# A change to a kernel

A Trainium2 kernel in raw Bass. Each change is traced through the code before it is run; then its result is given, and at the end why.

## The inputs

The reference program's inputs, by name, type and shape:

~~~text
L0_attn_X: float32 [2, 2048, 512]
L0_attn_ln_g: float32 [512]
L0_attn_ln_b: float32 [512]
L0_attn_Wq: float32 [512, 512]
L0_attn_bq: float32 [512]
L0_attn_Wk: float32 [512, 512]
L0_attn_bk: float32 [512]
L0_attn_Wv: float32 [512, 512]
L0_attn_bv: float32 [512]
L0_attn_Wo: float32 [512, 512]
L0_attn_bo: float32 [512]
L0_ffn_gate_up_packed: int32 [2816, 64]
L0_ffn_gate_up_scales: float16 [4, 2816]
L0_ffn_down_packed: int32 [512, 176]
L0_ffn_down_scales: float16 [11, 512]
~~~

## The kernel

This version passes the check below. Parts that the changes do not touch are left out, as marked.

~~~python
import concourse.bass as bass
import concourse.mybir as mybir
F32 = mybir.dt.float32
F32R = mybir.dt.float32r
F16 = mybir.dt.float16
BF16 = mybir.dt.bfloat16
I32 = mybir.dt.int32
U16 = mybir.dt.uint16
ALU = mybir.AluOpType
ACT = mybir.ActivationFunctionType
AX = mybir.AxisListType
B, S, D, H, DH = 2, 2048, 512, 16, 32
T = B * S
I = 1408
IC = I // 128
KC = D // 128
NT = T // 512
SC = float(1.0 / (32.0 ** 0.5))
NEG = -1.0e30
XS = 256.0
BASE = 16512
C0 = 7936
WD0 = C0 + 45056
A0 = C0 + 90112
X0 = A0 + 45056
H0 = X0 + 32768
XB0 = H0 + 20480
XR0 = XB0 + 8192
QS0 = A0
KP0 = C0 + 65536
LAG = 9
NE = 4
class Signal:
    def __init__(self, nc, name, step=1):
        self.sem, self.step, self.n, self.turn = nc.alloc_semaphore(name), step, 0, {}
    def up(self, key=None):
        self.n += self.step
        if key is not None:
            self.turn[key] = self.n
        return self.sem, self.step
    def at(self, key):
        return self.sem, self.turn.get(key, 0)
    def now(self):
        return self.sem, self.n
    def mark(self, key):
        self.turn[key] = self.n
class Ring:
    def __init__(self, banks):
        self.banks, self.took, self.place = banks, [], {}
    def take(self, key):
        if key not in self.place:
            self.place[key] = len(self.took)
            self.took.append(key)
        n = self.place[key]
        return self.banks[n % len(self.banks)], self.took[n - len(self.banks)] if n >= len(self.banks) else None
    def of(self, key):
        return self.banks[self.place[key] % len(self.banks)]
class Eng:
    def __init__(self, e):
        self.e, self.seen = e, {}
    def wait_ge(self, sem, value):
        if self.e is not None:
            assert value > 0, sem.name
            if self.seen.get(sem.name, 0) < value:
                self.seen[sem.name] = value
                self.e.wait_ge(sem, value)
    def then_inc(self, sem, value):
        return self
    def matmul(self, *a, **k):
        return self.e.matmul(*a, **k) if self.e else self
    def transpose(self, *a, **k):
        return self.e.transpose(*a, **k) if self.e else self
    def activation(self, *a, **k):
        return self.e.activation(*a, **k) if self.e else self
    def tensor_tensor(self, *a, **k):
        return self.e.tensor_tensor(*a, **k) if self.e else self
    def tensor_scalar(self, *a, **k):
        return self.e.tensor_scalar(*a, **k) if self.e else self
    def scalar_tensor_tensor(self, *a, **k):
        return self.e.scalar_tensor_tensor(*a, **k) if self.e else self
    def tensor_copy(self, *a, **k):
        return self.e.tensor_copy(*a, **k) if self.e else self
    def reduce_max(self, *a, **k):
        return self.e.reduce_max(*a, **k) if self.e else self
    def reciprocal(self, *a, **k):
        return self.e.reciprocal(*a, **k) if self.e else self
    def bn_stats(self, *a, **k):
        return self.e.bn_stats(*a, **k) if self.e else self
    def bn_aggr(self, *a, **k):
        return self.e.bn_aggr(*a, **k) if self.e else self
    def memset(self, *a, **k):
        return self.e.memset(*a, **k) if self.e else self
    def affine_select(self, *a, **k):
        return self.e.affine_select(*a, **k) if self.e else self
    def block_transpose(self, *a):
        return self.e.transpose(*a) if self.e else self
    def dma_start(self, *a, **k):
        return self.e.dma_start(*a, **k) if self.e else self
class Prog:
    def __init__(self, nc, a):
        self.nc, self.a, self.nuid = nc, a, 0
        self.xa = nc.dram_tensor("xa", [T, D], F32).ap()
        self.xc = nc.dram_tensor("xc", [T, D], F32).ap()
        self.dg = nc.dram_tensor("dg", [IC, 128, 1024], F16).ap()
        self.dd = nc.dram_tensor("dd", [IC, 128, 2 * D], F32).ap()
        self.dk = nc.dram_tensor("dk", [32, 4 * S], F16).ap()
        bank = [nc.alloc_psum_tensor(f"ps{i}", [128, 512], F32) for i in range(2)]
        pair = [nc.alloc_psum_tensor(f"pp{i}", [128, 2, 512], F32) for i in range(3)]
        self.b = [bank[0][:, :], bank[1][:, :]] + [pair[i][:, n, :] for i in range(3) for n in range(2)]
        self.signals = []
        self.constants()
# ... lines 112 to 118 left out
        self.out = Out(self)
    def at(self, shape, dt, off):
        self.nuid += 1
        return self.nc.alloc_sbuf_tensor_at(f"sb{self.nuid}", list(shape), dt, offset=BASE + off)
    def sign(self, name, step=1):
        s = Signal(self.nc, name, step)
        self.signals.append(s)
        return s
    def constants(self):
        o = 0
        def take(shape, dt, size):
            nonlocal o
            t = self.at(shape, dt, o)
            o += (size + 31) // 32 * 32
            return t
# ... lines 134 to 138 left out
        self.ones = take([128, 32], F32, 128)
# ... lines 140 to 146 left out
        self.bias = take([128, 4, 4], F32, 64)
        self.bvb = take([128, 512], F32, 2048)
        self.bob = take([128, 512], F32, 2048)
        self.sg = take([128, 22, 4], F32, 352)
        self.sd = take([128, 4, 11], F32, 176)
        self.junk = take([128, 512], BF16, 1024)
        assert o <= C0
    def ffn_memory(self):
        self.wg = self.at([128, IC, KC, 2, 128], F16, C0 + 22528)
        self.wd = self.at([128, IC, 2, D], F32R, WD0)
        self.x1 = [self.at([128, KC, 512], F16, X0 + 8192 * i) for i in range(2)]
        self.x2 = [self.at([128, KC, 512], F16, X0 + 8192 * i + 4096) for i in range(2)]
        self.acc = [[self.at([128, 512], F32, A0 + 6144 * u + 2048 * i) for i in range(3)] for u in range(2)]
        self.tmp = [self.at([128, 512], F32, A0 + 12288 + 2048 * i) for i in range(2)]
        self.ysb = [self.at([128, 512], F32, A0 + 16384 + 2048 * i) for i in range(4)]
        self.h1 = [self.at([128, 512], F32R, H0 + 2048 * i) for i in range(3)]
        self.h2 = [self.at([128, 512], F32R, H0 + 6144 + 2048 * i) for i in range(3)]
        self.sil = [self.at([128, 512], F32, H0 + 12288 + 2048 * i) for i in range(2)]
        self.h = [self.at([128, 512], F32, H0 + 16384 + 2048 * i) for i in range(2)]
        self.xb = [self.at([128, 512], F32, XB0 + 2048 * i) for i in range(4)]
        self.xr = [self.at([128, 512], F32, XR0 + 2048 * i) for i in range(4)]
        self.marks = self.at([32, 4, 512], F16, H0)
        self.rows = self.at([16, 128], F32, XR0 + 7168)
        o = X0 + 16384
        self.pk = self.at([128, IC, 192], I32, o)
        self.vv = self.at([128, 4, 768], U16, o + 8448)
        self.w32 = [self.at([128, 4, 128], F32, XR0 + 2048 * i) for i in range(2)]
        self.t1 = [self.at([128, 384], U16, XR0 + 4096 + 1536 * i) for i in range(2)]
        self.sc16 = self.at([11, 2816 + 512], F16, A0 + 24576 + 13312)
        self.sc32 = self.at([11, 2816 + 512], F32, A0 + 24576)
    def attention_memory(self):
        self.qs = self.at([128, 4, 2, S], F16, QS0)
        self.ks = self.at([128, 4, 2, S], F16, C0)
        self.v = self.at([128, 16, D], F32, C0 + 32768)
        o = QS0 + 32768
        self.kp = [self.at([128, 4, S], F16, KP0), self.at([128, 4, S], F16, o)]
        self.qp = [self.at([128, 4, S], F16, o + 65536 - 49152 * i) for i in range(2)]
        self.avn = self.qs[:, :, :, :].rearrange("p g a s -> p g (a s)").bitcast(F32)
def rsqrt_dve(e, p, out, x, scale, eps, mult, w, done=None, key=None):
    V = p.V
    v, g, t = w[:, 0, :], w[:, 1, :], w[:, 2, :]
    e.wait_ge(*V.now())
    e.tensor_scalar(v, x, scale / mult ** 2, eps / mult ** 2, ALU.mult, ALU.add).then_inc(*V.up())
    yield
    e.wait_ge(*V.now())
    e.tensor_scalar(t.bitcast(I32), v.bitcast(I32), 1, None, ALU.logical_shift_right).then_inc(*V.up())
    yield
    e.wait_ge(*V.now())
# ... lines 195 to 207 left out
def norm_dve(e, p, ready, done, key, scale=1.0, eps=1e-5):
    V = p.V
    st, mv, rs, w = p.st, p.mv, p.rs, p.w4
    for tb in range(4):
# ... lines 212 to 219 left out
    for tb in range(4):
# ... lines 221 to 242 left out
        self.ring, self.Y = Ring(p.b[0:4]), p.b[4:8]
# ... lines 244 to 271 left out
        for tt in range(NT):
# ... lines 273 to 318 left out
    def norm_v(self, tt):
        return [("stat", tt, tb) for tb in range(4)] + [("isd", tt)] * 13
    def norm_a(self, tt):
        return [("apply", tt, tb) for tb in range(4)]
    def gated(self, n):
        return (self.last_h if n == NT * IC - 1 else self.h_made).at(n)
    def split(self, n):
        return (self.last_h2 if n == NT * IC - 1 else self.h2_made).at(n)
    def wide(self, m):
        return (self.scaled if m % 3 == 2 else self.widened).at(m)
    def final(self, tt):
        return self.ph == 1 and tt == NT - 1
    def finish_a(self, tt):
        return [("square", tt, tb) for tb in range(4)]
    def finish_v(self, tt):
        return [("rms", tt)] * 12
    def finish_y(self, tt):
        return [("last", tt, tb) for tb in range(4)]
    def slots(self, tt):
        out = {}
        def place(events, quarters, counts):
            events = list(events)
            for at, k in zip(quarters, counts):
                out.setdefault(at, []).extend(events[:k])
                events = events[k:]
            assert not events
        def v(*chunks):
            return [(i, c) for i in chunks for c in (0, 1)]
        def a(*chunks):
            return [(i, c) for i in chunks for c in (2, 3)]
# ... lines 349 to 361 left out
    def evacuated(self, tt, i, c, u):
        by = self.ev_act if c == 0 or (c == 1 and u == 1) else self.ev_dve
        return by.at((tt, i, c, u))
    def bank_free(self, key):
        what, *at = key
        if what == "group":
            return self.evacuated(*at)
        if what == "turn":
            return self.x2_made.at(tuple(at))
        i, part = divmod(at[0], 3)
        return self.w_kept.at(at[0]) if part < 2 else self.wl_kept.at(i)
    def acc_ready(self, n, c, u):
        tt, i = divmod(n, IC)
        if c == 2 and u == 1:
            return self.added.at(n)
        return self.evacuated(tt, i, c - 1, u) if not (c == 1 and u == 1) else self.ev_act.at((tt, i, 0, 1))
def ffn_pe(e, p, f):
    ring = f.ring
    for what, *at in f.plan:
# ... lines 381 to 428 left out
        elif what == "down":
# ... lines 430 to 436 left out
            if i == 0 and tt == 0:
                e.wait_ge(*(f.vec_kept.at(0) if f.deq else p.out.y_made.at((1, 15))))
            if f.deq:
                e.wait_ge(*f.wl_kept.at(i))
# ... lines 441 to 443 left out
            e.matmul(y, h1[:, c], p.wd[:, i, 1, :], start=False, stop=False)
            e.matmul(y, h2[:, c], p.wd[:, i, 0, :], start=False, stop=i == IC - 1).then_inc(*f.down_done.up((n, tb)))
def widen_act(e, p, f, m):
    i, part = divmod(m, 3)
    if part == 2:
        return
    o = 384 * (i % 2) + 128 * part
    e.wait_ge(p.V.sem, f.decoded.turn.get(i, 0))
    if m >= 2:
        e.wait_ge(*f.w_turned.at(m - 2))
    e.activation(p.w32[m % 2][:, :, :].rearrange("p g (q b) -> p g q b", b=4),
                 p.vv[:, :, o:o + 128].bitcast(F16).rearrange("p b (g q) -> p g q b", g=4), ACT.Copy,
                 scale=16384.0).then_inc(*f.widened.up(m))
def ffn_act(e, p, f, plan):
    for what, *at in plan:
        if what == "scales":
            e.wait_ge(*f.sc_in.at("all"))
            e.activation(p.sc32[0:4, 0:2816], p.sc16[0:4, 0:2816], ACT.Copy).then_inc(*f.sc_wide.up(0))
            e.activation(p.sc32[0:11, 2816:3328], p.sc16[0:11, 2816:3328], ACT.Copy, scale=16384.0).then_inc(
                *f.sc_wide.up(1))
            e.wait_ge(*f.sc_turned.at(0))
            e.activation(p.sg[:, :, :].rearrange("p a b -> p (a b)"), p.b[4][:, 0:88], ACT.Copy,
                         scale=1.0 / XS).then_inc(
                *f.sc_kept.up(0))
            e.wait_ge(*f.sc_turned.at(1))
            e.activation(p.sd[:, :, :].rearrange("p a b -> p (a b)"), p.b[5][:, 0:44], ACT.Copy).then_inc(
                *f.sc_kept.up(1))
        elif what == "turn":
            tt, c = at
            e.wait_ge(*f.turned.at((tt, c)))
            if tt >= 2 and c == 0:
                e.wait_ge(*f.gu_done.at((tt - 2, IC - 1, KC - 1, 1)))
            e.activation(p.x1[tt % 2][:, c, :], f.ring.of(("turn", tt, c)), ACT.Copy, scale=XS).then_inc(
                *f.x1_made.up((tt, c)))
        elif what == "scaled":
            widen_act(e, p, f, at[0])
        elif what == "weight":
# ... lines 481 to 483 left out
            if part < 2:
                e.activation(p.wg[:, IC - 1 - i, :, part, :], bank.rearrange("p (g o) -> p g o", g=4), ACT.Copy).then_inc(
                    *f.w_kept.up(at[0]))
            else:
                e.activation(p.wd[:, i, 0, :], bank, ACT.Copy).then_inc(*f.w_kept.up(at[0]))
            if at[0] + 2 < 3 * IC:
                widen_act(e, p, f, at[0] + 2)
# ... lines 491 to 586 left out
def ffn_dve(e, p, f, plan, gens):
    V = p.V
    for what, *at in plan:
# ... lines 590 to 606 left out
        elif what == "turn":
# ... lines 608 to 611 left out
            e.scalar_tensor_tensor(p.x2[tt % 2][:, c, :], f.ring.of(("turn", tt, c)), XS, p.x1[tt % 2][:, c, :],
                                   ALU.mult, ALU.subtract).then_inc(*f.x2_made.up((tt, c)))
        elif what == "weight":
            i, part = divmod(at[0], 3)
            if part == 2:
                e.wait_ge(*f.w_kept.at(at[0]))
                e.tensor_tensor(p.wd[:, i, 1, :], f.ring.of(("weight", at[0])), p.wd[:, i, 0, :],
                                ALU.subtract).then_inc(*f.wl_kept.up(i))
        elif what == "vectors":
            e.wait_ge(*f.vec_turned.at(0))
            e.tensor_copy(p.bias[:, :, :].rearrange("p a b -> p (a b)"), p.b[7][:, 0:16]).then_inc(*f.vec_kept.up(0))
            e.wait_ge(*f.vec_kept.now())
            e.tensor_scalar(p.bias[:, 2, :], p.bias[:, 2, :], SC, None, ALU.mult).then_inc(*f.vec_kept.up(1))
        elif what == "evac":
            tt, i, c, u = at
            n = tt * IC + i
            if c == 0 or (c == 1 and u == 1):
                continue
            a = p.acc[u][n % 3][:, :]
            e.wait_ge(*f.gu_done.at((tt, i, c, u)))
            if f.deq:
                e.wait_ge(*f.sc_kept.at(0))
            e.wait_ge(*f.acc_ready(n, c, u))
            e.scalar_tensor_tensor(a, f.ring.of(("group", *at)), p.sg[:, IC * u + i, c:c + 1], a, ALU.mult,
                                   ALU.add).then_inc(*f.ev_dve.up((tt, i, c, u)))
        elif what == "settle":
            if f.ph == 1:
                for q in range(4):
                    e.wait_ge(*p.out.stored[q].at((1, 3)))
        elif what == "silu":
# ... lines 642 to 644 left out
            elif n == NT * IC - 1:
                e.wait_ge(*f.silu_done.at(n))
                e.wait_ge(*f.ev_dve.at((NT - 1, IC - 1, 3, 1)))
                e.wait_ge(*f.h2_made.at(n - 2))
                e.tensor_tensor(p.h[n % 2][:, :], p.sil[n % 2][:, :], p.acc[1][n % 3][:, :], ALU.mult).then_inc(
                    *f.last_h.up(n))
        elif what == "h2" and at[0] == NT * IC - 1:
# ... lines 652 to 675 left out
def isd_dve(e, p, f, tt):
    yield from rsqrt_dve(e, p, p.rs[:, :], p.mv[:, :, 1], 1.0, 1e-5, 1.0, p.w4)
    e.wait_ge(*p.V.now())
    e.scalar_tensor_tensor(p.w4[:, 0, :], p.mv[:, :, 0], -1.0, p.rs[:, :], ALU.mult, ALU.mult).then_inc(*f.isd_made.up(tt))
    yield
def gate_dve(e, p, f, n):
    e.wait_ge(*f.silu_done.at(n))
    e.wait_ge(*f.ev_dve.at((n // IC, n % IC, 3, 1)))
    if n >= 2:
        e.wait_ge(*f.h2_made.at(n - 2))
    e.tensor_tensor(p.h[n % 2][:, :], p.sil[n % 2][:, :], p.acc[1][n % 3][:, :], ALU.mult).then_inc(*f.h_made.up(n))
def constants_pool(e, p):
    c = p.set_signals
    e.memset(p.idf[:, :], 0.0).then_inc(*c.up("i0"))
    e.memset(p.mS[:, :], 0.0).then_inc(*c.up("s0"))
    e.memset(p.mT[:, :], 0.0).then_inc(*c.up("t0"))
    e.memset(p.ones[:, :], 1.0).then_inc(*c.up())
    e.wait_ge(*c.at("i0"))
    e.affine_select(out=p.idf[:, :], in_=p.idf[:, :], compare_op=ALU.not_equal, fill=1.0, base=0,
                    pattern=[[-1, 128]], channel_multiplier=1).then_inc(*c.up("identity"))
    e.wait_ge(*c.at("s0"))
    e.affine_select(out=p.mS[:, :], in_=p.mS[:, :], compare_op=ALU.is_ge, fill=NEG, base=0,
                    pattern=[[-1, 128]], channel_multiplier=1).then_inc(*c.up())
# ... lines 699 to 705 left out
    for s in range(2):
        e.wait_ge(*c.now())
        e.affine_select(out=p.marks[:, :, :], in_=p.marks[:, :, :], compare_op=ALU.not_equal, fill=1.0,
                        base=-4 * s, pattern=[[-1, 4], [0, 512]], channel_multiplier=1).then_inc(*c.up("marks"))
def halves(f, n):
    if f.deq and n < IC:
        return (slice(0, 256), (n, "half")), (slice(256, 512), n)
    return (slice(0, 512), n),
def ffn_pool(e, p, f, plan):
    for what, *at in plan:
# ... lines 716 to 744 left out
        elif what == "silu":
            n = at[0]
            if not (f.deq and n < IC) and n < NT * IC - 1:
# ... lines 748 to 751 left out
                if n == IC:
                    e.wait_ge(*f.h_made.at(n - 1))
                e.tensor_tensor(p.h[n % 2][:, :], p.sil[n % 2][:, :], p.acc[1][n % 3][:, :], ALU.mult).then_inc(
                    *f.h_made.up(n))
        elif what == "last" and at[0] < NT - 1:
# ... lines 757 to 759 left out
            e.wait_ge(*f.res_in.at(tt))
            e.tensor_tensor(x, x, p.ysb[tb][:, :], ALU.add).then_inc(*f.x_out.up((tt, tb)))
        elif what == "h2" and at[0] < NT * IC - 1:
            n = at[0]
            e.wait_ge(*f.h1_made.at(n))
            if n >= 3:
                e.wait_ge(*f.down_done.at((n - 3, 3)))
            for x, key in halves(f, n):
                e.tensor_tensor(p.h2[n % 3][:, x], p.h[n % 2][:, x], p.h1[n % 3][:, x], ALU.subtract).then_inc(
                    *f.h2_made.up(key))
def weight_pieces(p, i):
    return ((p.wg[:, IC - 1 - i, :, :, :].rearrange("p a b c -> p (a b c)"), p.dg[i]),
            (p.wd[:, i, :, :].rearrange("p a b -> p (a b)").bitcast(F32), p.dd[i]))
def ffn_load_sp(e, p, f, tt):
    if tt >= 1:
        e.wait_ge(*f.turned.at((tt - 1, KC - 1)))
    if f.ph == 1:
        e.wait_ge(*p.out.stored[tt % 4].at((tt // 4, 3)))
    for tb in range(4):
        e.dma_start(p.xb[tb][:, :], f.src[tt, tb]).then_inc(*f.x_in.up(tt))
def first_sp(e, p, f):
    a = p.a
    ffn_load_sp(e, p, f, 0)
    e.dma_start(p.sc16[0:4, 0:2816], a["L0_ffn_gate_up_scales"]).then_inc(*f.sc_in.up())
    e.dma_start(p.sc16[0:11, 2816:3328], a["L0_ffn_down_scales"]).then_inc(*f.sc_in.up("all"))
    gu = a["L0_ffn_gate_up_packed"].rearrange("(u i p) w -> u p i w", u=2, p=128)
    for u in range(2):
# ... lines 787 to 790 left out
    for n, name in enumerate(("ln_g", "ln_b", "bq", "bk")):
        e.dma_start(p.rows[4 * n:4 * n + 4, :], a[f"L0_attn_{name}"].rearrange("(c p) -> c p", p=128)).then_inc(
            *f.vec_in.up())
    e.dma_start(p.bvb[:, :], a["L0_attn_bv"].partition_broadcast(128)).then_inc(*f.vec_in.up())
    e.dma_start(p.bob[:, :], a["L0_attn_bo"].partition_broadcast(128)).then_inc(*f.vec_in.up("all"))
    e.wait_ge(*p.set_signals.at("marks"))
# ... lines 797 to 832 left out
class Qkv:
    def __init__(self, p):
        self.p = p
        self.raw = [[p.at([128, KC, D], F32, o) for o in raw]
                    for raw in ((A0 + 24576, A0 + 32768, A0 + 65536), (C0 + 24576, C0, XR0))]
        o = QS0 + 32768
        self.wh = [p.at([128, KC, D], F32R, o + 16384 * i) for i in range(3)]
        self.wl = [p.at([128, KC, D], F32R, o + 16384 * i + 8192) for i in range(3)]
        self.wh[2], self.wl[2] = self.wl[2], self.wh[2]
        self.xnt = [p.at([128, 512], F32, KP0 + 16384 + 2048 * i) for i in range(2)]
        self.q32 = [p.at([128, 512], F32, KP0 + 20480 + 2048 * i) for i in range(2)]
        xo = [KP0, o + 49152]
        self.xh = [p.at([128, KC, 512], F32R, xo[i]) for i in range(2)]
        self.xl = [p.at([128, KC, 512], F32R, xo[i] + 8192) for i in range(2)]
        self.x_in = p.sign("q_x_in", 16)
        self.w_in = [p.sign(f"q_w_in{n}", 16) for n in range(3)]
        names = ("normed", "turned", "xnt_made", "xh_made", "xl_made", "wh_made", "wl_made", "proj_done", "q_wide",
                 "q_hi", "q_lo", "v_made")
        (self.normed, self.turned, self.xnt_made, self.xh_made, self.xl_made, self.wh_made, self.wl_made,
         self.proj_done, self.q_wide, self.q_hi, self.q_lo, self.v_made) = (p.sign("q_" + x) for x in names)
        self.src = p.xa.rearrange("(b n t p) d -> b n t p d", b=B, t=4, p=128)
        self.ring = [Ring(p.b[2:8]) for _ in range(B)]
    def load_sp(self, e, b, tt):
        p = self.p
        e.wait_ge(*p.f[0].stored.at(4 * b + tt))
        if tt:
            e.wait_ge(*self.turned.at((b, tt - 1, 3)))
        for tb in range(4):
            e.dma_start(p.xb[tb][:, :], self.src[b, tt, tb]).then_inc(*self.x_in.up((b, tt)))
    def weight_sp(self, e, b, n):
        w = self.p.a["L0_attn_" + ("Wq", "Wk", "Wv")[n]].rearrange("(c p) n -> p c n", p=128)
        e.dma_start(self.raw[b][n][:, :, :], w).then_inc(*self.w_in[n].up(b))
    def norm(self, e, b, tt):
        yield from norm_dve(e, self.p, self.x_in.at((b, tt)), self.normed, (b, tt), 1.0 + 1e-5, 1e-10)
    def order(self, b):
        f = self.p.f[0]
        tail = (f.finish_a(NT - 1), f.finish_v(NT - 1), f.finish_y(NT - 1)) if b == 0 else ([], [], [])
        yield "turn", 0, 0
        yield "turn", 0, 1
        yield "split", 1, 0
        yield "turn", 0, 2
        yield "turn", 0, 3
        yield "split", 0, 0
        yield "load", 1
        yield "split", 1, 1
        yield "split", 0, 1
        yield "split", 1, 2
        yield "split", 1, 3
        yield "split", 0, 2
        yield "split", 0, 3
        if b == 0:
            yield from (("split", 2, c) for c in range(KC))
        yield from (("tail", x) for x in tail[0])
        if b == 0:
            yield from [("norm", 1)] * 8
        beside = {1: [("tail", x) for x in tail[1] + tail[2]] + [("norm", 1)] * 8}
        if b:
            beside.update({4: [("split", 2, 0), ("split", 2, 1)], 5: [("split", 2, 2)], 6: [("split", 2, 3)]})
        for tt in range(4):
            norms = 24 if tt < 3 else 0
            if tt == 3:
                yield "stack", 0
            for g in range(8 if tt < 3 else 2):
                yield "features", tt, g // 2, 1 - g % 2
                if tt == 0:
                    yield from beside.get(g, ())
                    norms -= (8 if b else 16) if g == 1 else 0
                for _ in range(4):
                    if norms:
                        norms -= 1
                        yield "norm", tt + 1
            if tt < 3:
                for tb in range(4):
                    yield "values", tt, tb
                    yield "turn", tt + 1, tb
            if tt < 2:
                yield "load", tt + 2
    def bank_free(self, b, key):
        what, *at = key
        if what == "features":
            return self.q_wide.at((b, *at))
        return self.v_made.at((b, *at))
def qkv_project(e, p, b, tt, key, lh, ll, rh, rl):
    q = p.qkv
    bank, before = q.ring[b].take(key)
# ... lines 918 to 928 left out
def values_pe(e, p, b, tt, tb):
    q, i, c0 = p.qkv, tt % 2, slice(128 * tb, 128 * tb + 128)
    e.wait_ge(*q.wl_made.at((b, 2, 3)))
    yield from qkv_project(e, p, b, tt, ("values", tt, tb), lambda c: q.xh[i][:, c, c0], lambda c: q.xl[i][:, c, c0],
                           lambda c: q.wh[2][:, c, :], lambda c: q.wl[2][:, c, :])
def features_pe(e, p, b, tt, f, n):
    q, i, fs = p.qkv, tt % 2, slice(128 * f, 128 * f + 128)
    e.wait_ge(*q.wl_made.at((b, n, f)))
    yield from qkv_project(e, p, b, tt, ("features", tt, f, n), lambda c: q.wh[n][:, c, fs],
                           lambda c: q.wl[n][:, c, fs], lambda c: q.xh[i][:, c, :], lambda c: q.xl[i][:, c, :])
def qkv_pe(e, p, b):
    q = p.qkv
    for what, *at in q.order(b):
# ... lines 942 to 954 left out
        elif what == "features":
            tt, f, n = at
            if tt == 0 and f == 0 and n == 1:
                if b == 0:
                    e.wait_ge(*p.f[0].y_copied.at((NT - 1, 3)))
                else:
                    e.wait_ge(*p.out.y_made.at((0, 15)))
            for _ in features_pe(e, p, b, *at):
                pass
# ... lines 964 to 966 left out
def qkv_act(e, p, b):
    q = p.qkv
    for what, *at in q.order(b):
        if what == "turn":
# ... lines 971 to 977 left out
            e.activation(q.xnt[c % 2][:, :], p.b[c % 2], ACT.Identity, scale=p.bias[:, 0, c:c + 1],
                         bias=p.bias[:, 1, c:c + 1]).then_inc(*q.xnt_made.up((b, tt, c)))
        elif what == "split":
            n, f = at
            x = slice(128 * f, 128 * f + 128)
            e.wait_ge(*q.w_in[n].at(b))
            if n == 2 and b:
                for s in p.out.stored[0:2]:
                    e.wait_ge(*s.at((0, 3)))
            if n == 0:
                e.wait_ge(*q.wl_made.at((b, 1, f)))
            e.activation(q.wh[n][:, :, x], q.raw[b][n][:, :, x], ACT.Copy).then_inc(*q.wh_made.up((b, n, f)))
        elif what == "tail":
            ffn_act(e, p, p.f[0], at)
        elif what == "features":
            features_act(e, p, b, *at)
def features_act(e, p, b, tt, f, n):
    q = p.qkv
    s = (4 * tt + f) * 2 + 1 - n
    e.wait_ge(*q.proj_done.at((b, "features", tt, f, n)))
    if s >= 2:
        e.wait_ge(*q.q_lo.at((b, *divmod(s // 2 - 1, 4), n)))
    e.activation(q.q32[s % 2][:, :], q.ring[b].of(("features", tt, f, n)), ACT.Identity,
                 scale=SC if n == 0 else 1.0, bias=p.bias[:, 2 + n, f:f + 1]).then_inc(
        *q.q_wide.up((b, tt, f, n)))
def qkv_dve(e, p, b):
    q = p.qkv
    gens = {}
    for what, *at in q.order(b):
        if what == "turn":
            tt, c = at
            i = tt % 2
            e.wait_ge(*q.xnt_made.at((b, tt, c)))
            if c == 0 and tt >= 2:
                e.wait_ge(*q.proj_done.at((b, "values", tt - 2, 3)))
            elif c == 0 and tt == 1 and b:
                for s in p.out.stored:
                    e.wait_ge(*s.at((0, 3)))
            elif c == 0 and tt == 0 and b == 0:
                e.wait_ge(*p.f[0].w_out.at("all"))
            e.tensor_copy(q.xh[i][:, c, :], q.xnt[c % 2][:, :]).then_inc(*q.xh_made.up((b, tt, c)))
            e.wait_ge(*q.xh_made.now())
            e.tensor_tensor(q.xl[i][:, c, :], q.xnt[c % 2][:, :], q.xh[i][:, c, :], ALU.subtract).then_inc(
                *q.xl_made.up((b, tt, c)))
        elif what == "split":
            n, f = at
            x = slice(128 * f, 128 * f + 128)
            e.wait_ge(*q.wh_made.at((b, n, f)))
            e.tensor_tensor(q.wl[n][:, :, x], q.raw[b][n][:, :, x], q.wh[n][:, :, x], ALU.subtract).then_inc(
                *q.wl_made.up((b, n, f)))
        elif what == "tail":
            ffn_dve(e, p, p.f[0], at, gens)
        elif what == "norm":
            if at[0] not in gens:
                gens[at[0]] = q.norm(e, b, at[0])
            next(gens[at[0]], 0)
        elif what == "features":
            features_dve(e, p, b, *at)
        elif what == "values":
            values_dve(e, p, b, *at)
def features_dve(e, p, b, tt, f, n):
    q = p.qkv
    s = ((4 * tt + f) * 2 + 1 - n) % 2
    e.wait_ge(*q.q_wide.at((b, tt, f, n)))
    if b == 0 and f == 2:
        e.wait_ge(*p.f[0].final_out.at((NT - 1, 0)))
    e.tensor_copy((p.qs, p.ks)[n][:, f, 0, 512 * tt:512 * tt + 512], q.q32[s][:, :]).then_inc(
        *q.q_hi.up((b, tt, f, n)))
def values_dve(e, p, b, tt, tb):
    q = p.qkv
    e.wait_ge(*q.proj_done.at((b, "values", tt, tb)))
    e.tensor_tensor(p.v[:, 4 * tt + tb, :], q.ring[b].of(("values", tt, tb)), p.bvb[:, :], ALU.add).then_inc(
        *q.v_made.up((b, tt, tb)))
def qkv_pool(e, p, b):
    q = p.qkv
    for what, *at in q.order(b):
        if what == "tail":
            ffn_pool(e, p, p.f[0], at)
        elif what == "features":
            features_pool(e, p, b, *at)
def features_pool(e, p, b, tt, f, n):
    q = p.qkv
    s = ((4 * tt + f) * 2 + 1 - n) % 2
    dst, ts = (p.qs, p.ks)[n], slice(512 * tt, 512 * tt + 512)
    e.wait_ge(*q.q_hi.at((b, tt, f, n)))
    e.tensor_tensor(dst[:, f, 1, ts], q.q32[s][:, :], dst[:, f, 0, ts], ALU.subtract).then_inc(
        *q.q_lo.up((b, tt, f, n)))
def qkv_sp(e, p, b):
    q = p.qkv
    for what, *at in q.order(b):
        if what == "load":
            q.load_sp(e, b, at[0])
        elif what == "tail":
            ffn_sp(e, p, p.f[0], at)
        elif what == "stack":
            p.att.stack_sp(e, b, 0, slice(0, 1536), "first")
# ... lines 1074 to 1101 left out
    def bank(self, b, n, j):
        s, w = 4 * n + j, self.wide[b]
        if s < w:
            return 3 + (s + 1) % 3, s - 3
        k = (s - w) % 6
        return (k, s - 6 if s >= w + 6 else None) if k < 3 else (3 + (w + k + 1) % 3, s - 6)
    def place(self, n):
        g = 3 * len(self.steps) // 4
        if n < g:
            return n % NE, n - NE
        i = (n - g) % (NE + 2)
        return i, n - NE - 2 if n >= g + NE + 2 else g - NE + i if i < NE else None
    def offset(self, n):
        hg, qt, kt = self.steps[n]
        return max(0, kt - 4 * qt) * 128
# ... lines 1117 to 1137 left out
    def last_step(self, hg):
        return 40 * hg + 39
# ... lines 1140 to 1168 left out
        def unit():
            got = next(units, None)
            if got is None:
                return False
            for ev in got[0]:
                if ev[0] == "rows":
                    rowed.add(ev[1:])
                out.append(ev)
                if ev == ("rows", 0, 1):
                    out.append(("stack", 1))
            spent[0] += got[1]
            return True
        def advance(w):
            work[0] += w
            if parts:
                out.append(parts.pop(0))
                spent[0] += 450 if out[-1][0] == "invert" else 0
            while spent[0] < min(first + work[0] * pace * 2, 40000 + work[0] * pace) and unit():
                pass
# ... lines 1188 to 1194 left out
        for tb in range(4):
# ... lines 1196 to 1198 left out
        first = spent[0]
# ... lines 1200 to 1227 left out
        after = out[out.index(("rows", 3, 3)):]
# ... lines 1229 to 1232 left out
    def sum_up(self, out, parts, n):
        out.append(("total", n))
        hg, qt, kt = self.steps[n]
        if kt == 4 * qt + 3:
            parts += [("invert", hg, qt, c) for c in range(3)] + [("none",)] * 4 + [("level", hg, qt)]
class MaxRing:
    def __init__(self, p):
        self.banks, self.took, self.place, self.prev, self.at = [p.b[0], p.b[1]], [], {}, {}, -1
        self.third = p.b[2]
        self.last = {}
    def begin(self):
        if len(self.banks) == 2:
            self.banks.append(self.third)
    def take(self, key):
        if key not in self.place:
            self.at = (self.at + 1) % len(self.banks)
            self.place[key] = self.at
            self.prev[key] = self.last.get(self.at)
            self.last[self.at] = key
        return self.of(key), self.prev[key]
    def of(self, key):
        return (self.banks + [self.third])[self.place[key]]
def att_bank_free(p, b, key):
    return p.att.max_red.at((b, *key[1:])) if key[0] == "max" else p.att.row_kept.at((b, *key[1:]))
def att_pe(e, p, b):
    t, q = p.att, p.qkv
    ring, AV, RS = t.mring[b], p.b[6], p.b[7]
    values = {}
# ... lines 1261 to 1464 left out
def add_steps(e, p, b, n, made, many=2):
    t, off = p.att, p.att.offset(n)
    for h in range(4 // many):
        c = slice(many * h, many * h + many)
        e.wait_ge(*t.av_done.at((b, n - 1)))
        e.wait_ge(*t.exp_done.at((b, n, many * h + many - 1)))
        x = t.E[t.place(n - 1)[0]][:, c, off:512]
        e.tensor_tensor(x, x, t.E[t.place(n)[0]][:, c, off:512], ALU.add).then_inc(*made.up((b, n, h)))
# ... lines 1473 to 1493 left out
def att_sp(e, p, b):
    t = p.att
    for what, *at in t.plan[b]:
        if what == "stack":
            t.stack_sp(e, b, at[0], slice(0 if at[0] else 1536, S))
        elif what == "rows":
# ... lines 1500 to 1503 left out
            if s.n:
                e.wait_ge(*s.now())
            e.wait_ge(*t.row_kept.at((b, hg, qt)))
            for j in range(1, 4):
                e.dma_start(p.qp[i][96:128, j, x], p.qp[i][96:128, 0, x]).then_inc(*s.up((b, hg, qt)))
        elif what == "wo":
            for j in range(4):
                e.wait_ge(*t.stacked[1][j].at((b, 3)))
            e.dma_start(p.out.wraw[:, :, :], p.a["L0_attn_Wo"].rearrange("(c p) n -> p c n", p=128)).then_inc(
                *p.out.w_in.up(b))
class Out:
    def __init__(self, p):
        self.p = p
        o = QS0 + 32768
        self.wraw = p.at([128, KC, D], F32, C0)
        self.wh, self.wl = (p.at([128, KC, D], F32R, C0 + 8192 + 8192 * i) for i in range(2))
        self.ah = [p.at([128, KC, 512], F32R, x) for x in (KP0, o)]
        self.al = [p.at([128, KC, 512], F32R, x + 8192) for x in (KP0, o)]
        self.xr = [[p.at([128, 512], F32, (o + 32768 if i < 12 or b == 0 else XR0 - 24576) + 2048 * i)
                    for i in range(16)] for b in range(B)]
        self.w_in = p.sign("o_w_in", 16)
        self.x_in = [p.sign(f"o_x_in{q}", 16) for q in range(4)]
        self.stored = [p.sign(f"o_stored{q}", 16) for q in range(4)]
        (self.wh_made, self.low_made, self.ah_made, self.al_made, self.biased, self.done, self.y_made) = (
            p.sign("o_" + x) for x in ("wh_made", "low_made", "ah_made", "al_made", "biased", "done", "y_made"))
        self.src = p.xa.rearrange("(b n t p) d -> b n t p d", b=B, t=4, p=128)
        self.dst = p.xc.rearrange("(b n t p) d -> b n t p d", b=B, t=4, p=128)
    def beside(self, b):
        return [0, 0, 0] + [2] * 12 + [99]
def out_wo_act(e, p, b, c):
    o = p.out
    e.wait_ge(*o.w_in.at(b))
    e.activation(o.wh[:, c, :], o.wraw[:, c, :], ACT.Copy).then_inc(*o.wh_made.up((b, c)))
def out_wo_pool(e, p, b, c):
    o = p.out
    e.wait_ge(*o.wh_made.at((b, c)))
    e.tensor_tensor(o.wl[:, c, :], o.wraw[:, c, :], o.wh[:, c, :], ALU.subtract).then_inc(*o.low_made.up((b, "w", c)))
def out_split_act(e, p, b, q, c):
    o = p.out
    e.wait_ge(*p.att.normed.at((b, c, q)))
    if q >= 2:
        e.wait_ge(*o.done.at((b, 4 * (q - 2) + 3)))
    elif q == 1:
        e.wait_ge(*p.att.exp_done.at((b, 159, 3)))
    else:
        e.wait_ge(*p.att.exp_done.at((b, p.att.last_step(2), 3)))
    e.activation(o.ah[q % 2][:, c, :], p.avn[:, c, 512 * q:512 * q + 512], ACT.Copy).then_inc(*o.ah_made.up((b, q, c)))
def out_split_low(e, p, b, q, c, made):
    o = p.out
    e.wait_ge(*o.ah_made.at((b, q, c)))
    e.tensor_tensor(o.al[q % 2][:, c, :], p.avn[:, c, 512 * q:512 * q + 512], o.ah[q % 2][:, c, :],
                    ALU.subtract).then_inc(*made.up((b, q, c)))
def out_pe(e, p, b):
    o, t = p.out, p.att
    for n in range(16):
        q, tb = divmod(n, 4)
        i, c0 = q % 2, slice(128 * tb, 128 * tb + 128)
        if n >= 8:
            e.wait_ge(*o.y_made.at((b, n - 8)))
        elif n == 0:
            e.wait_ge(*t.max_red.at((b, "end")))
# ... lines 1565 to 1568 left out
        for c in range(KC):
# ... lines 1570 to 1573 left out
            k = e.matmul(p.b[n % 8], o.al[i][:, c, c0], o.wh[:, c, :], start=False, stop=c == KC - 1)
        k.then_inc(*o.done.up((b, n)))
def out_act(e, p, b):
    for n in range(0, 12, 4):
        for c in range(KC):
            out_split_act(e, p, b, n // 4 + 1, c)
    if b:
        e.wait_ge(*p.f[0].squared.at((NT - 1, 3)))
        e.activation(p.ss[:, :], p.ss[:, :], ACT.Silu, scale=0.0).then_inc(*p.f[1].squared.up("table"))
def out_dve(e, p, b):
    o = p.out
    beside = p.qkv.norm(e, 1, 0) if b == 0 else norm_dve(e, p, p.f[1].x_in.at(0), p.f[1].normed, (0,))
    for n in range(16):
        q, tb = divmod(n, 4)
        if tb == 0 and q < 3:
            for c in range(KC):
                out_split_low(e, p, b, q + 1, c, o.al_made)
        x = o.xr[b][n][:, :]
        e.wait_ge(*o.done.at((b, n)))
        e.wait_ge(*o.biased.at((b, n)))
        e.tensor_tensor(x, p.b[n % 8], x, ALU.add).then_inc(*o.y_made.up((b, n)))
        for _ in range(o.beside(b)[n]):
            next(beside, 0)
def out_pool(e, p, b):
    o = p.out
    for n in range(16):
        x = o.xr[b][n][:, :]
        e.wait_ge(*o.x_in[n // 4].at(b))
        e.tensor_tensor(x, x, p.bob[:, :], ALU.add).then_inc(*o.biased.up((b, n)))
def out_sp(e, p, b):
    o, t, f = p.out, p.att, p.f[1]
# ... lines 1605 to 1611 left out
        for tb in range(4):
# ... lines 1613 to 1616 left out
    e.wait_ge(*o.low_made.at((b, "w", 3)))
    if b == 0:
        for n in (1, 0, 2):
            p.qkv.weight_sp(e, 1, n)
    else:
        e.wait_ge(*p.f[0].w_out.at("all"))
    first = [x for i in range(IC) for x in ((i, 0), (i, 1)) if x[0] < IC - 1 and (x[1] == 0 or i < 5)]
    first += [(9, 1), (10, 1)]
    for n in range(16):
        if b == 1:
            for i, u in first[2 * n:2 * n + 2]:
                load_piece_sp(e, p, f, i, u)
            if n == 12:
                e.wait_ge(*o.done.at((1, 11)))
                for i in range(5, 9):
                    load_piece_sp(e, p, f, i, 1)
        e.wait_ge(*o.y_made.at((b, n)))
        e.dma_start(o.dst[b, n // 4, n % 4], o.xr[b][n][:, :]).then_inc(*o.stored[n // 4].up((b, 3)))
    if b == 1:
        load_piece_sp(e, p, f, IC - 1, 0)
def load_piece_sp(e, p, f, i, u):
    s, d = weight_pieces(p, i)[u]
    e.dma_start(s, d).then_inc(*(f.wg_in, f.wd_in)[u][i].up(0))
def tensor_program(e, p):
    ffn_pe(e, p, p.f[0])
    for b in range(B):
        qkv_pe(e, p, b)
        att_pe(e, p, b)
        out_pe(e, p, b)
    ffn_pe(e, p, p.f[1])
def vector_program(e, p):
    ffn_dve(e, p, p.f[0], p.f[0].plan, {})
    for b in range(B):
        qkv_dve(e, p, b)
        att_dve(e, p, b)
        out_dve(e, p, b)
    ffn_dve(e, p, p.f[1], p.f[1].plan, {})
def scalar_program(e, p):
    ffn_act(e, p, p.f[0], p.f[0].plan)
    for b in range(B):
        qkv_act(e, p, b)
        att_act(e, p, b)
        out_act(e, p, b)
    ffn_act(e, p, p.f[1], p.f[1].plan)
def gpsimd_program(e, p):
    constants_pool(e, p)
    ffn_pool(e, p, p.f[0], p.f[0].plan)
    for b in range(B):
        qkv_pool(e, p, b)
        att_pool(e, p, b)
        out_pool(e, p, b)
    ffn_pool(e, p, p.f[1], p.f[1].plan)
def sync_program(e, p):
    first_sp(e, p, p.f[0])
    ffn_sp(e, p, p.f[0], p.f[0].plan)
    for b in range(B):
        qkv_sp(e, p, b)
        att_sp(e, p, b)
        out_sp(e, p, b)
    ffn_sp(e, p, p.f[1], p.f[1].plan)
    e.wait_ge(*p.f[1].stored.at(NT - 1))
def program(nc, a):
    p = Prog(nc, a)
    for engine in (tensor_program, vector_program, scalar_program, gpsimd_program, sync_program):
# ... lines 1681 to 1685 left out
        def _(e):
            sync_program(Eng(e), p)
        @block.tensor
        def _(e):
            tensor_program(Eng(e), p)
        @block.vector
        def _(e):
            vector_program(Eng(e), p)
        @block.scalar
        def _(e):
            scalar_program(Eng(e), p)
        @block.gpsimd
        def _(e):
            gpsimd_program(Eng(e), p)
_INS = ["L0_attn_X", "L0_attn_ln_g", "L0_attn_ln_b", "L0_attn_Wq", "L0_attn_bq", "L0_attn_Wk", "L0_attn_bk",
        "L0_attn_Wv", "L0_attn_bv", "L0_attn_Wo", "L0_attn_bo", "L0_ffn_gate_up_packed", "L0_ffn_gate_up_scales",
        "L0_ffn_down_packed", "L0_ffn_down_scales"]
def kernel(**inputs):
# ... lines 1704 to 1708 left out
    for name in _INS:
        x = np.ascontiguousarray(inputs[name])
        arrays[name] = x
        a[name] = nc.dram_tensor(name, x.shape, mybir.dt.from_np(x.dtype), kind="ExternalInput").ap()
    a["out"] = nc.dram_tensor("out", (B, S, D), F32, kind="ExternalOutput").ap()
# ... lines 1714 to 1717 left out
~~~

## The check

Each version is built for the chip and then run in the instruction-level simulator with its race detector on. The run must end, and the outputs must be finite and agree with the reference within bounds. A version can fail by a data race, a semaphore race, a deadlock, NaN or inf, wrong values, a read of memory that it has not written, or a refusal by the build. The simulator fills memory that was never written with NaN and refuses most reads of bytes that still belong to an earlier tile.

## Change 1, to the kernel above

~~~diff
--- before.py
+++ after.py
@@ -1,7 +1,6 @@
 import concourse.bass as bass
 import concourse.mybir as mybir
 F32 = mybir.dt.float32
-F32R = mybir.dt.float32r
 F16 = mybir.dt.float16
 BF16 = mybir.dt.bfloat16
 I32 = mybir.dt.int32
@@ -18,9 +17,12 @@
 SC = float(1.0 / (32.0 ** 0.5))
 NEG = -1.0e30
 XS = 256.0
+HS = 256.0
+PS = 64.0
 BASE = 16512
 C0 = 7936
-WD0 = C0 + 45056
+WG0 = C0 + 20480
+WD0 = WG0 + 22528
 A0 = C0 + 90112
 X0 = A0 + 45056
 H0 = X0 + 32768
@@ -102,7 +104,7 @@
         self.xa = nc.dram_tensor("xa", [T, D], F32).ap()
         self.xc = nc.dram_tensor("xc", [T, D], F32).ap()
         self.dg = nc.dram_tensor("dg", [IC, 128, 1024], F16).ap()
-        self.dd = nc.dram_tensor("dd", [IC, 128, 2 * D], F32).ap()
+        self.dd = nc.dram_tensor("dd", [IC, 128, 2 * D], F16).ap()
         self.dk = nc.dram_tensor("dk", [32, 4 * S], F16).ap()
         bank = [nc.alloc_psum_tensor(f"ps{i}", [128, 512], F32) for i in range(2)]
         pair = [nc.alloc_psum_tensor(f"pp{i}", [128, 2, 512], F32) for i in range(3)]
@@ -152,15 +154,15 @@
         self.junk = take([128, 512], BF16, 1024)
         assert o <= C0
     def ffn_memory(self):
-        self.wg = self.at([128, IC, KC, 2, 128], F16, C0 + 22528)
-        self.wd = self.at([128, IC, 2, D], F32R, WD0)
+        self.wg = self.at([128, IC, KC, 2, 128], F16, WG0)
+        self.wd = self.at([128, IC, 2, D], F16, WD0)
         self.x1 = [self.at([128, KC, 512], F16, X0 + 8192 * i) for i in range(2)]
         self.x2 = [self.at([128, KC, 512], F16, X0 + 8192 * i + 4096) for i in range(2)]
         self.acc = [[self.at([128, 512], F32, A0 + 6144 * u + 2048 * i) for i in range(3)] for u in range(2)]
         self.tmp = [self.at([128, 512], F32, A0 + 12288 + 2048 * i) for i in range(2)]
         self.ysb = [self.at([128, 512], F32, A0 + 16384 + 2048 * i) for i in range(4)]
-        self.h1 = [self.at([128, 512], F32R, H0 + 2048 * i) for i in range(3)]
-        self.h2 = [self.at([128, 512], F32R, H0 + 6144 + 2048 * i) for i in range(3)]
+        self.h1 = [self.at([128, 512], F16, H0 + 2048 * i) for i in range(3)]
+        self.h2 = [self.at([128, 512], F16, H0 + 6144 + 2048 * i) for i in range(3)]
         self.sil = [self.at([128, 512], F32, H0 + 12288 + 2048 * i) for i in range(2)]
         self.h = [self.at([128, 512], F32, H0 + 16384 + 2048 * i) for i in range(2)]
         self.xb = [self.at([128, 512], F32, XB0 + 2048 * i) for i in range(4)]
@@ -459,12 +461,13 @@
         if what == "scales":
             e.wait_ge(*f.sc_in.at("all"))
             e.activation(p.sc32[0:4, 0:2816], p.sc16[0:4, 0:2816], ACT.Copy).then_inc(*f.sc_wide.up(0))
-            e.activation(p.sc32[0:11, 2816:3328], p.sc16[0:11, 2816:3328], ACT.Copy, scale=16384.0).then_inc(
+            e.activation(p.sc32[0:11, 2816:3328], p.sc16[0:11, 2816:3328], ACT.Copy, scale=16384.0 * HS).then_inc(
                 *f.sc_wide.up(1))
             e.wait_ge(*f.sc_turned.at(0))
-            e.activation(p.sg[:, :, :].rearrange("p a b -> p (a b)"), p.b[4][:, 0:88], ACT.Copy,
-                         scale=1.0 / XS).then_inc(
-                *f.sc_kept.up(0))
+            e.activation(p.sg[:, 0:IC, :].rearrange("p a b -> p (a b)"), p.b[4][:, 0:44], ACT.Copy,
+                         scale=1.0 / XS).then_inc(*f.sc_kept.up("gate"))
+            e.activation(p.sg[:, IC:2 * IC, :].rearrange("p a b -> p (a b)"), p.b[4][:, 44:88], ACT.Copy,
+                         scale=1.0 / (XS * HS)).then_inc(*f.sc_kept.up(0))
             e.wait_ge(*f.sc_turned.at(1))
             e.activation(p.sd[:, :, :].rearrange("p a b -> p (a b)"), p.b[5][:, 0:44], ACT.Copy).then_inc(
                 *f.sc_kept.up(1))
@@ -622,6 +625,7 @@
             e.tensor_copy(p.bias[:, :, :].rearrange("p a b -> p (a b)"), p.b[7][:, 0:16]).then_inc(*f.vec_kept.up(0))
             e.wait_ge(*f.vec_kept.now())
             e.tensor_scalar(p.bias[:, 2, :], p.bias[:, 2, :], SC, None, ALU.mult).then_inc(*f.vec_kept.up(1))
+            e.tensor_scalar(p.bias[:, 0:2, :], p.bias[:, 0:2, :], PS, None, ALU.mult).then_inc(*f.vec_kept.up(2))
         elif what == "evac":
             tt, i, c, u = at
             n = tt * IC + i
@@ -689,7 +693,7 @@
     e.memset(p.idf[:, :], 0.0).then_inc(*c.up("i0"))
     e.memset(p.mS[:, :], 0.0).then_inc(*c.up("s0"))
     e.memset(p.mT[:, :], 0.0).then_inc(*c.up("t0"))
-    e.memset(p.ones[:, :], 1.0).then_inc(*c.up())
+    e.memset(p.ones[:, :], 1.0 / PS).then_inc(*c.up())
     e.wait_ge(*c.at("i0"))
     e.affine_select(out=p.idf[:, :], in_=p.idf[:, :], compare_op=ALU.not_equal, fill=1.0, base=0,
                     pattern=[[-1, 128]], channel_multiplier=1).then_inc(*c.up("identity"))
@@ -769,7 +773,7 @@
                     *f.h2_made.up(key))
 def weight_pieces(p, i):
     return ((p.wg[:, IC - 1 - i, :, :, :].rearrange("p a b c -> p (a b c)"), p.dg[i]),
-            (p.wd[:, i, :, :].rearrange("p a b -> p (a b)").bitcast(F32), p.dd[i]))
+            (p.wd[:, i, :, :].rearrange("p a b -> p (a b)"), p.dd[i]))
 def ffn_load_sp(e, p, f, tt):
     if tt >= 1:
         e.wait_ge(*f.turned.at((tt - 1, KC - 1)))
@@ -836,14 +840,13 @@
         self.raw = [[p.at([128, KC, D], F32, o) for o in raw]
                     for raw in ((A0 + 24576, A0 + 32768, A0 + 65536), (C0 + 24576, C0, XR0))]
         o = QS0 + 32768
-        self.wh = [p.at([128, KC, D], F32R, o + 16384 * i) for i in range(3)]
-        self.wl = [p.at([128, KC, D], F32R, o + 16384 * i + 8192) for i in range(3)]
-        self.wh[2], self.wl[2] = self.wl[2], self.wh[2]
+        self.wh = [p.at([128, KC, D], F16, o + 8192 + 8192 * i) for i in range(3)]
+        self.wl = [p.at([128, KC, D], F16, o + 12288 + 8192 * i) for i in range(3)]
         self.xnt = [p.at([128, 512], F32, KP0 + 16384 + 2048 * i) for i in range(2)]
         self.q32 = [p.at([128, 512], F32, KP0 + 20480 + 2048 * i) for i in range(2)]
         xo = [KP0, o + 49152]
-        self.xh = [p.at([128, KC, 512], F32R, xo[i]) for i in range(2)]
-        self.xl = [p.at([128, KC, 512], F32R, xo[i] + 8192) for i in range(2)]
+        self.xh = [p.at([128, KC, 512], F16, xo[i]) for i in range(2)]
+        self.xl = [p.at([128, KC, 512], F16, xo[i] + 8192) for i in range(2)]
         self.x_in = p.sign("q_x_in", 16)
         self.w_in = [p.sign(f"q_w_in{n}", 16) for n in range(3)]
         names = ("normed", "turned", "xnt_made", "xh_made", "xl_made", "wh_made", "wl_made", "proj_done", "q_wide",
@@ -984,9 +987,7 @@
             if n == 2 and b:
                 for s in p.out.stored[0:2]:
                     e.wait_ge(*s.at((0, 3)))
-            if n == 0:
-                e.wait_ge(*q.wl_made.at((b, 1, f)))
-            e.activation(q.wh[n][:, :, x], q.raw[b][n][:, :, x], ACT.Copy).then_inc(*q.wh_made.up((b, n, f)))
+            e.activation(q.wh[n][:, :, x], q.raw[b][n][:, :, x], ACT.Copy, scale=PS).then_inc(*q.wh_made.up((b, n, f)))
         elif what == "tail":
             ffn_act(e, p, p.f[0], at)
         elif what == "features":
@@ -998,7 +999,7 @@
     if s >= 2:
         e.wait_ge(*q.q_lo.at((b, *divmod(s // 2 - 1, 4), n)))
     e.activation(q.q32[s % 2][:, :], q.ring[b].of(("features", tt, f, n)), ACT.Identity,
-                 scale=SC if n == 0 else 1.0, bias=p.bias[:, 2 + n, f:f + 1]).then_inc(
+                 scale=(SC if n == 0 else 1.0) / PS ** 2, bias=p.bias[:, 2 + n, f:f + 1]).then_inc(
         *q.q_wide.up((b, tt, f, n)))
 def qkv_dve(e, p, b):
     q = p.qkv
@@ -1023,8 +1024,8 @@
             n, f = at
             x = slice(128 * f, 128 * f + 128)
             e.wait_ge(*q.wh_made.at((b, n, f)))
-            e.tensor_tensor(q.wl[n][:, :, x], q.raw[b][n][:, :, x], q.wh[n][:, :, x], ALU.subtract).then_inc(
-                *q.wl_made.up((b, n, f)))
+            e.scalar_tensor_tensor(q.wl[n][:, :, x], q.raw[b][n][:, :, x], PS, q.wh[n][:, :, x], ALU.mult,
+                                   ALU.subtract).then_inc(*q.wl_made.up((b, n, f)))
         elif what == "tail":
             ffn_dve(e, p, p.f[0], at, gens)
         elif what == "norm":
@@ -1041,13 +1042,15 @@
     e.wait_ge(*q.q_wide.at((b, tt, f, n)))
     if b == 0 and f == 2:
         e.wait_ge(*p.f[0].final_out.at((NT - 1, 0)))
+    if b and tt == 0 and f == 0 and n == 1:
+        e.wait_ge(*q.wl_made.at((b, 0, 3)))
     e.tensor_copy((p.qs, p.ks)[n][:, f, 0, 512 * tt:512 * tt + 512], q.q32[s][:, :]).then_inc(
         *q.q_hi.up((b, tt, f, n)))
 def values_dve(e, p, b, tt, tb):
     q = p.qkv
     e.wait_ge(*q.proj_done.at((b, "values", tt, tb)))
-    e.tensor_tensor(p.v[:, 4 * tt + tb, :], q.ring[b].of(("values", tt, tb)), p.bvb[:, :], ALU.add).then_inc(
-        *q.v_made.up((b, tt, tb)))
+    e.scalar_tensor_tensor(p.v[:, 4 * tt + tb, :], q.ring[b].of(("values", tt, tb)), 1.0 / PS ** 2, p.bvb[:, :], ALU.mult,
+                           ALU.add).then_inc(*q.v_made.up((b, tt, tb)))
 def qkv_pool(e, p, b):
     q = p.qkv
     for what, *at in q.order(b):
@@ -1516,9 +1519,9 @@
         self.p = p
         o = QS0 + 32768
         self.wraw = p.at([128, KC, D], F32, C0)
-        self.wh, self.wl = (p.at([128, KC, D], F32R, C0 + 8192 + 8192 * i) for i in range(2))
-        self.ah = [p.at([128, KC, 512], F32R, x) for x in (KP0, o)]
-        self.al = [p.at([128, KC, 512], F32R, x + 8192) for x in (KP0, o)]
+        self.wh, self.wl = (p.at([128, KC, D], F16, C0 + 8192 + 8192 * i) for i in range(2))
+        self.ah = [p.at([128, KC, 512], F16, x) for x in (KP0, o)]
+        self.al = [p.at([128, KC, 512], F16, x + 8192) for x in (KP0, o)]
         self.xr = [[p.at([128, 512], F32, (o + 32768 if i < 12 or b == 0 else XR0 - 24576) + 2048 * i)
                     for i in range(16)] for b in range(B)]
         self.w_in = p.sign("o_w_in", 16)
@@ -1533,6 +1536,8 @@
 def out_wo_act(e, p, b, c):
     o = p.out
     e.wait_ge(*o.w_in.at(b))
+    e.activation(o.wraw[:, c, :], o.wraw[:, c, :], ACT.Copy, scale=PS).then_inc(*o.wh_made.up())
+    e.wait_ge(*o.wh_made.now())
     e.activation(o.wh[:, c, :], o.wraw[:, c, :], ACT.Copy).then_inc(*o.wh_made.up((b, c)))
 def out_wo_pool(e, p, b, c):
     o = p.out
@@ -1591,7 +1596,7 @@
         x = o.xr[b][n][:, :]
         e.wait_ge(*o.done.at((b, n)))
         e.wait_ge(*o.biased.at((b, n)))
-        e.tensor_tensor(x, p.b[n % 8], x, ALU.add).then_inc(*o.y_made.up((b, n)))
+        e.scalar_tensor_tensor(x, p.b[n % 8], 1.0 / PS ** 2, x, ALU.mult, ALU.add).then_inc(*o.y_made.up((b, n)))
         for _ in range(o.beside(b)[n]):
             next(beside, 0)
 def out_pool(e, p, b):
@@ -1620,20 +1625,13 @@
             p.qkv.weight_sp(e, 1, n)
     else:
         e.wait_ge(*p.f[0].w_out.at("all"))
-    first = [x for i in range(IC) for x in ((i, 0), (i, 1)) if x[0] < IC - 1 and (x[1] == 0 or i < 5)]
-    first += [(9, 1), (10, 1)]
+    pieces = [(i, u) for i in range(IC) for u in range(2)]
     for n in range(16):
         if b == 1:
-            for i, u in first[2 * n:2 * n + 2]:
+            for i, u in pieces[2 * n:2 * n + 2]:
                 load_piece_sp(e, p, f, i, u)
-            if n == 12:
-                e.wait_ge(*o.done.at((1, 11)))
-                for i in range(5, 9):
-                    load_piece_sp(e, p, f, i, 1)
         e.wait_ge(*o.y_made.at((b, n)))
         e.dma_start(o.dst[b, n // 4, n % 4], o.xr[b][n][:, :]).then_inc(*o.stored[n // 4].up((b, 3)))
-    if b == 1:
-        load_piece_sp(e, p, f, IC - 1, 0)
 def load_piece_sp(e, p, f, i, u):
     s, d = weight_pieces(p, i)[u]
     e.dma_start(s, d).then_inc(*(f.wg_in, f.wd_in)[u][i].up(0))
~~~

### Trace

1. Hunks in order.
 - `F32R` dropped; `HS = 256.0`, `PS = 64.0`; `WG0 = C0 + 20480`, `WD0 = WG0 + 22528`.
 - `dd`, `wd`, `h1`, `h2` become F16.
 - "scales": down scale times HS; `sg` made by two copies, signals `sc_kept` "gate" and 0.
 - "vectors": `bias[:, 0:2]` times PS, signal `vec_kept` 2.
 - `ones` is 1/PS.
 - `weight_pieces` loses its bitcast.
 - Qkv `wh`, `wl`, `xh`, `xl` become F16; `wh`/`wl` move; the swap of index 2 goes.
 - ACT split loses the wait on `wl_made (b,1,f)` and gains `scale=PS`; DVE split, features and values rescale; `features_dve` gains a wait.
 - Out: F16 `wh`, `wl`, `ah`, `al`; in-place scaling of `wraw`; result scaled by 1/PS².
 - `out_sp`: 22 pieces two per n, no `done (1,11)` wait, no late last piece.

2. Bytes of the FFN weights. `wg` is 11·4·2·128·2 = 22528, so C0+20480..43008. `wd` is 11·2·512·2 = 22528, so C0+43008..65536, which is exactly KP0. Out has `wraw` C0..8192, `wh` C0+8192..12288, `wl` C0+16384..20480. `wl` ends where `wg` begins.

3. Does the removed `e.wait_ge(*o.done.at((1, 11)))` leave a race? It protected `ah[0]`/`al[0]` at KP0 from the old `wd` pieces 5 to 8. Now no piece goes past KP0. The late piece (10,0) protected the old F32R `wl` up to C0+24576; slot 0 is now C0+20480..22528, above `wl`. Both waits lost their objects.

4. Loop: n=0 loads (0,0),(0,1); n=5 loads (5,0),(5,1); n=10 loads (10,0),(10,1); later slices are empty. Each of the 22 pieces is signalled once on `wg_in[i]`/`wd_in[i]`.

5. Can the n=0 pieces overwrite live `v`? `wg` slot 10 is C0+40960..43008 and `wd[0]` is C0+43008..45056: tiles 4 and 5 of `v`. Before, the same point wrote C0+43008..49152, tiles 5 to 8. `sum_up` ends a group at `kt == 4 * qt + 3`, so kt ascends, and tile 4 is read before tile 5 by the same matmul stream. The Trainium skill's TensorE page says matmuls complete in program order, so whatever ordered the tile 5 read orders tile 4 too. From n=1 on, `y_made (1,0)` stands in front.

6. Phase 0 `wg` now shares C0+20480 with `ks[2]`, half 1. `ks` is written from `q_wide`, after `proj_done`, after every FFN matmul on PE; the `dg` stores are covered by `p.f[0].w_out.at("all")` in the first DVE turn. Safe.

7. Qkv weights, with o = A0+32768: `wh` at A0+40960, 49152, 57344 and `wl` at A0+45056, 53248, 61440, each 4096, ending at A0+65536. `raw[0]` is at A0+24576..32768, 32768..40960 and 65536..73728: disjoint. The removed wait existed because old `wh[0]` lay on `raw[0][1]`. Its reason is gone.

8. b=0 under the FFN tail: the range covers `x1`, `x2` (A0+45056..61440) and the head of `pk`. Old `wh[1]` was already written by ACT over `x1[1]` (A0+53248) at split (1,0), so ACT was past the last gate/up group by then. `x2[1]` is now hit by `wh[2]`, later on the same engine; `pk` is dead.

9. b=1 under Out: new `wh[0]` lies on `al[1]` (A0+40960..45056), read until `done (0,15)`. Two "turn" events precede split (1,0) on ACT, and the transposes they consume come after `out_pe` on PE. The waits in that ACT branch are left out, but it reads `p.b[c % 2]`, which those transposes fill.

10. `raw[1][1]` lies on `ks[0]` and `raw[1][0]` on `ks[3]`. Is a raw read open when the first q_hi writes? The added `q.wl_made.at((b, 0, 3))` closes it: (0,3) is the last split of n=0 and n=1 in `order`, issued earlier on the same DVE queue, so there is no deadlock either.

11. Attention buffers: `qp[1]` is o+16384 = A0+49152..65536. The new `wh[2]`, `wl[2]` at A0+57344..65536 lie inside it; the old ones (A0+65536..81920) did not. Is values(3,·), which runs inside attention, ordered before ("stack", 1) writes `qp[1]`? `stack_sp` and most of the plan are left out. The old code already had to hold stack 1 behind every tt=3 features group, since `kp[1]` covered `wh[0]`. Whether that wait also covers values cannot be read. This stays open.

12. Scales of attention: xnt·64 by weights·64, undone by `1/PS ** 2` in features and values. `ones` = 1/64 gives, if it sums the rows, reciprocals 64 times larger, so `avn`·64; with Wo·64 the `1/PS ** 2` in `out_dve` restores it. 64 is a power of two. F16 range: normalised x times 64, before `ln_g` and `ln_b`, stays in the hundreds.

13. FFN scales: up half of `sg` divided by HS, down weights multiplied by HS: cancels. h/256 in F16 plus a low part reaches down to the subnormal step, about 6e-8, thus about 1e-5 on h: small.

14. `sc_kept.at(0)` is now the second increment, so consumers waiting on it see both halves. `vec_kept` 2 follows a wait on 0 and touches rows 0:2, disjoint from row 2. The ACT reader of rows 0:2 comes eight tiles later; its own wait is left out, but it follows many later DVE signals from a strict FIFO queue.

15. `wraw` in place: `wh_made.up()` then `wait_ge(*o.wh_made.now())` on ACT, then the copy; Pool waits for the keyed second increment, so it reads scaled data. The b=1 raw loads over C0 still wait for `low_made (b,"w",3)`.

16. Legality: F16 pairs in the matmuls; new F16 writes go to SBUF only, so the 4-byte PSUM write rule is untouched; each DVE instruction has at most one PSUM input; Pool touches SBUF alone.

17. Weighing: no printed line shows a fault. The riskiest new access is the `qp[1]` stacking over `wh[2]`/`wl[2]` of step 11, whose order is in unseen lines; if values were not covered it would be a data race. The riskiest printed one, raw against `ks`, is closed by the added `wl_made` wait. The forecast is a pass, with the race as the alternative.

Verdict before the run: it passes the check (chance of passing: 63 in 100).

### Result

The version passed the check. It also gave the right result on a Trainium2 chip.

## Why change 1 passed

A near version failed with a data race:

~~~text
RaceCondition: Single-core race (core 0)
WRITE(sb21_69) without proper synchronization with prior op READ(sb111_159) which is PE instruction #9953, but this WRITE is only synchronized with PE instructions through #9951. The current op is SDMA packets on HWDGE queue of SP (qSPDynamicHW) engines 0,1,2,3,4,5,6,7,8,9,10,11,12,13,14,15 (#592 on engine 0).
Prior Instruction I-14857 :  PE Matmult out=[dt.float32@ps0_set:[[512, 128], [1, 512]]] in=[dt.float16@sb110_158_set:[[2048, 128], [1, 512]], dt.float16@sb111_159_set:[[2048, 128], [1, 128]]] start_tensor_calc=False stop_tensor_calc=False tile_size=(128, 128) tile_position=(0, 0) 
[cut]
~~~

From that version to this one:

~~~diff
--- before.py
+++ after.py
@@ -22,5 +22,6 @@
 BASE = 16512
 C0 = 7936
-WD0 = C0 + 45056
+WG0 = C0 + 20480
+WD0 = WG0 + 22528
 A0 = C0 + 90112
 X0 = A0 + 45056
@@ -154,5 +155,5 @@
         assert o <= C0
     def ffn_memory(self):
-        self.wg = self.at([128, IC, KC, 2, 128], F16, C0 + 22528)
+        self.wg = self.at([128, IC, KC, 2, 128], F16, WG0)
         self.wd = self.at([128, IC, 2, D], F16, WD0)
         self.x1 = [self.at([128, KC, 512], F16, X0 + 8192 * i) for i in range(2)]
@@ -1625,18 +1626,11 @@
     else:
         e.wait_ge(*p.f[0].w_out.at("all"))
-    first = [x for i in range(IC) for x in ((i, 0), (i, 1)) if x[0] < IC - 1 and (x[1] == 0 or i < 5)]
-    first += [(9, 1), (10, 1)]
+    pieces = [(i, u) for i in range(IC) for u in range(2)]
     for n in range(16):
         if b == 1:
-            for i, u in first[2 * n:2 * n + 2]:
+            for i, u in pieces[2 * n:2 * n + 2]:
                 load_piece_sp(e, p, f, i, u)
-            if n == 12:
-                e.wait_ge(*o.done.at((1, 11)))
-                for i in range(5, 9):
-                    load_piece_sp(e, p, f, i, 1)
         e.wait_ge(*o.y_made.at((b, n)))
         e.dma_start(o.dst[b, n // 4, n % 4], o.xr[b][n][:, :]).then_inc(*o.stored[n // 4].up((b, 3)))
-    if b == 1:
-        load_piece_sp(e, p, f, IC - 1, 0)
 def load_piece_sp(e, p, f, i, u):
     s, d = weight_pieces(p, i)[u]
~~~

The tight place is KP0 = C0+65536, where Out keeps `ah[0]`. In the near version `wg` began at C0+22528, so F16 `wd` occupied C0+45056..67584. Its last piece, `wd[10]`, fell on C0+65536..67584, the first half of `ah[0]`. There `first` holds 10+5+2 entries with (10,1) at index 16, so it was issued at n=8, after only `y_made` (1,7). Matmuls n=8 to 11 read `ah[0]` again (q=2).

The message fits: the prior op is a PE Matmult into ps0 (bank 8 % 8) whose 128-column operand `sb111_159` is likely `ah[0]`, with `sb110_158` likely `wl`. The write is by SP DMA into `sb21_69`, likely `wd`.

The passing kernel's F32R `wd` pieces 5 to 8 covered `ah[0]` and `al[0]` and waited on `o.done.at((1, 11))`. Pieces 9 and 10 lay beyond and could go early. Halving the pieces moved piece 10 onto the buffer without that wait.

Here `WG0 = C0 + 20480`, exactly the end of F16 `wl`, makes `WD0 = WG0 + 22528` end `wd` at C0+65536. No piece touches KP0, so the `done` wait is not needed. The rule is in the code and message: a DMA into bytes PE reads needs a wait covering that read.

The trace in hindsight. Steps 2 and 3 decided it: the end of `wd` "exactly KP0" and of `wl` at C0+20480 take away what the removed waits protected.

Step 5 is false in "tiles 5 to 8": C0+43008..49152 minus C0+32768 is 10240..16384, tiles 5 to 7 of `v`. Its argument about tile 4 is unaffected.

Steps 9, 11, 12 and 14 rested in part on left-out lines: the ACT turn waits, `stack_sp`, the use of `ones`, and the wait of the reader of the scaled bias rows. The pass settles the open doubt of step 11 for the simulator's race detector, and the scale factors of step 12 for the check's data. The chip run gave right values; it does not show which wait orders `qp[1]` after the values matmuls.

To carry over. When element size halves in a buffer laid over another phase's memory, recompute which piece lands on each live buffer and whether that piece, by its index in the issue order, still has the wait its bytes need.
